# A change to a kernel

A Trainium2 kernel in raw Bass. Each change is traced through the code before it is run; then its result is given, and at the end why.

## The inputs

From the reference program:

~~~python
kernel_name = 'mk_conv_preact_d2_conv_nchw128_1a9ae1'
~~~

The reference program's inputs, by name, type and shape:

~~~text
x: float32 [16, 128, 64, 64]
L0_conv_g_pos: float32 [3, 128, 128, 3, 3]
L0_conv_g_neg: float32 [3, 128, 128, 3, 3]
L0_conv_bias: float32 [128]
L0_conv_input_factor: float32 []
L0_conv_output_factor: float32 []
L1_conv_Wq: float32 [64, 128]
L1_conv_Wk: float32 [64, 128]
L1_conv_Wv: float32 [64, 128]
L1_conv_B: float32 [64, 64]
L1_conv_Wm: float32 [128, 64]
~~~

## The kernel

This version passes the check below. Parts that the changes do not touch are left out, as marked.

~~~python
from contextlib import ExitStack
import concourse.bass as bass
from concourse import mybir
ALU = mybir.AluOpType
ACT = mybir.ActivationFunctionType
F32 = mybir.dt.float32
F16 = mybir.dt.float16
I16 = mybir.dt.int16
P = 128
B, H, W = 16, 64, 64
NP = 3
IC = 64
GROUP = 4
EPS = 1e-5
ROWS = 16
NG = H // ROWS
PX = ROWS * W
HALF = PX // 2
TILES = ROWS // 4
HPX = 2 * PX
HALVES = 2
STEPS = HALVES * NP
SLOTS = 6 * STEPS
FIRST = 22
CYCLE = 9
RING = 4
# ... lines 27 to 55 left out
WSCALE = 64.0
STEP = 2.0 ** -8
CSCALE = 4.0
PRODUCTS = 6
KAPPA = C * 0.01 / STEP / CSCALE
CLIP = 16.0 / STEP
ROOT = (KAPPA * ALPHA) ** 0.5
def conv_layers_kernel(nc, x, g_pos, g_neg, bias, in_factor, out_factor, Wq, Wk, Wv, Bm, Wm, out):
    x_v = x.rearrange("b c h w -> c b (h w)")
    out_v = out.rearrange("b c h w -> c b (h w)")
    gp_v = g_pos.rearrange("i o c y x -> o i (c y x)")
    gn_v = g_neg.rearrange("i o c y x -> o i (c y x)")
    ctx = ExitStack()
    with ctx:
        def sb(name, shape, dt=F32):
            return ctx.enter_context(nc.sbuf_tensor(name, shape, dt))
        def sem(name):
            return ctx.enter_context(nc.semaphore(name))
        xr = [sb(f"xr{i}", [P, H * W]) for i in range(RING)]
        f = sb("f", [P, H + 2, W])
        T = sb("T", [P, 2, 3, H // 4, 2, W], F16)
        shared = sb("shared", [P, NP * 4 * 3 * P + 4 * 3 * P])
        y2 = [shared[:, k * PX:(k + 1) * PX] for k in range(2)]
        second = [shared[:, 4 * PX + k * HALF:4 * PX + (k + 1) * HALF] for k in range(4)]
        t32 = sb("t32", [P, 3, TILES, 2, W])
        WH = sb("WH", [P, NP, 3, PRODUCTS, P], F16)
        WL = sb("WL", [P, NP, 3, PRODUCTS, P], F16)
        q16 = [sb(f"q16{i}", [P, PX], I16) for i in range(2)]
        m2 = sb("m2", [P, 2, HALF])
        duo = sb("duo", [P, 3, HALF])
        duo_flat = duo[:, :, :].rearrange("p a n -> p (a n)")
        delta = duo_flat[:, 0:PX].rearrange("p (t k c) -> p t k c", k=4, c=W)
        ab = duo_flat[:, PX:PX + HALF].rearrange("p (t e c) -> p t e c", e=2, c=W)
        uall = sb("uall", [P, NP, HPX], I16)
        u = [uall[:, i, :] for i in range(NP)]
        junk = sb("junk", [P, PX], F16)
        zf = second[3]
        z32 = sb("z32", [P, PX])
        last_t = T[:, :, :, :, :, :].rearrange("p a b c d e -> p (a b c d e)")
        last_f = f[:, :, :].rearrange("p r w -> p (r w)").bitcast(F16)
        def work(name, dt, size):
            first = sb(name, [P, size], dt) if dt == F16 else second[("ek", "ekv", "rec").index(name)]
            half_words = size * (2 if dt == F32 else 1)
            out = [first[:, :] if dt == F16 else first]
            src, at = (last_f, free_f) if name == "rec" else (last_t, free_t)
            for k in range(1, NG):
                piece = src[:, at[0]:at[0] + half_words]
                out.append(piece.bitcast(F32) if dt == F32 else piece)
                at[0] += half_words
            return out
        free_t, free_f = [0], [0]
        zh = work("zh", F16, PX)
        zl = work("zl", F16, PX)
        ek = work("ek", F32, HALF)
        ekv = work("ekv", F32, HALF)
        rec = work("rec", F32, HALF)
        def two(name, shape):
            return [sb(f"{name}{i}", shape) for i in range(2)]
        shift = two("shift", [P, 1])
        moments = [sb(f"moments{i}", [P, 2, NG]) for i in range(2)]
# ... lines 116 to 121 stand in the diff
        gv = two("gv", [P, 1])
        rs = two("rs", [P, 1])
        sc1 = sb("sc1", [P, 1])
        bi1 = sb("bi1", [P, 1])
        bi2 = sb("bi2", [P, 1])
        wqkv = [sb(f"wqkv{i}", [P, 3 * IC], F16) for i in range(2)]
        eb2 = sb("eb2", [P, P])
        wmf = sb("wmf", [P, P])
        ident = sb("ident", [P, P])
        gsum = sb("gsum", [P, P])
        mask = sb("mask", [P, GROUP])
        mask_made = sem("mask_made")
        mhalf = sb("mhalf", [P, 1])
        bcol = sb("bcol", [P, 1])
        inf = sb("inf", [P, 1])
        outf = sb("outf", [P, 1])
        fin = sb("fin", [P, 1])
        CK = P * 9
        gp = xr[2][:, 0:NP * CK]
        gn = xr[3][:, 0:NP * CK]
        U = shared[:, 0:NP * 4 * 3 * P].rearrange("p (i j y c) -> p i j y c", i=NP, j=4, y=3)
        parts = shared[:, NP * 4 * 3 * P:(NP + 1) * 4 * 3 * P].rearrange("p (j y c) -> p j y c", j=4, y=3)
        eye4 = sb("eye4", [P, P])
        wqk_in, wv_in, bm_in, wm_in = (xr[3][:, NP * CK + n * P:NP * CK + (n + 1) * P] for n in range(4))
        A = [ctx.enter_context(nc.psum_tensor(f"A{i}", [P, 2, HALF], F32)) for i in range(2)]
        low_pair = ctx.enter_context(nc.psum_tensor("B", [P, 2, HALF], F32))
        last_pair = ctx.enter_context(nc.psum_tensor("L", [P, 2, HALF], F32))
        L = [last_pair[:, i, :] for i in range(2)]
        banks = [[t[:, 0, :], t[:, 1, :]] for t in (last_pair, A[0], A[1], low_pair)]
        QUART = HALF // 2
        sums = [[t[:, :, at:at + QUART] for at in (0, QUART)] for t in (last_pair, A[0], A[1], low_pair)]
        def by_half(t):
            return t.rearrange("p (r n) -> p r n", n=QUART)
        loaded = [sem(f"loaded{g}") for g in range(NG)]
        stored = [sem(f"stored{g}") for g in range(NG)]
        g_loaded = [sem(f"g_loaded{i}") for i in range(NP)]
        small_loaded = sem("small_loaded")
        factors_loaded = sem("factors_loaded")
        pads_zero = sem("pads_zero")
# ... lines 161 to 172 stand in the diff
        small_turned = sem("small_turned")
        small_high = sem("small_high")
        small_done = sem("small_done")
        low_ready = sem("low_ready")
        mid_ready = sem("mid_ready")
        plus_made = sem("plus_made")
        minus_made = sem("minus_made")
        inner_made = sem("inner_made")
        m2_copied = sem("m2_copied")
        mid_mixed = sem("mid_mixed")
        conv_ready = sem("conv_ready")
        rounded = sem("rounded")
        doubled = sem("doubled")
        clipped = sem("clipped")
        clipped_last = sem("clipped_last")
        summed = sem("summed")
        combined = sem("combined")
# ... lines 190 to 200 left out
        stats_in = [sem("stats_in0"), sem("stats_in1")]
        shifted = [sem("shifted0"), sem("shifted1")]
        passed = [sem("passed0"), sem("passed1")]
# ... lines 204 to 235 left out
        def waits_apart(eng, *waits):
            values = [v if isinstance(v, int) else eng.to_reg(v) for _, v in waits]
            eng.wait_ge(consts_made, 1)
# ... lines 239 to 244 left out
        def tap_weights(i):
            return gp[:, i * CK:(i + 1) * CK].rearrange("p (c y x) -> p x y c", y=3, x=3)
# ... lines 247 to 274 left out
                for k in range(RING):
                    phase(p + k, (2 + k) % RING, (True, True, True, True))
            phase(B - 2, (B - 2) % RING, (True, True, True, True))
            phase(B - 1, (B - 1) % RING, (True, True, True, False))
            phase(B, B % RING, (True, True, False, False))
        @block.sync
        def _(sp):
            def load(image, m, g):
                cols = slice(g * PX, (g + 1) * PX)
                sp.dma_start(xr[m][:, cols].rearrange("p (a n) -> p a n", a=1),
                             x_v[:, bass.ds(image, 1), cols]).then_inc(loaded[g], 16)
            def store(image, m, k):
                if isinstance(image, int) and image == B - 1:
                    sp.wait_ge(second_done, k + 1)
                else:
                    sp.wait_ge(y_added[k % 2], nth(image, 32, 16 * (k // 2) + 15))
                cols = slice(k * PX, (k + 1) * PX)
# ... lines 292 to 304 stand in the diff
            sp.dma_start(wqk_in[IC:P, :], Wk).then_inc(small_loaded, 16)
            sp.dma_start(wv_in[0:IC, :], Wv).then_inc(small_loaded, 16)
            sp.wait_ge(zeroed, 1)
            sp.dma_start(bm_in[0:IC, 0:IC], Bm).then_inc(small_loaded, 16)
# ... lines 309 to 314 stand in the diff
            def phase(p, m, images):
                prev2, prev, cur, nxt = images
                if prev2:
                    for k in range(1, NG):
                        store(p - 2, (m + 2) % RING, k)
                if isinstance(p, int) and p == 0:
# ... lines 321 to 328 stand in the diff
                        sp.wait_ge(stats_in[0], nth(p + 1, NG, g))
                        if prev2:
                            sp.wait_ge(stored[g], nth(p, 16, 15, 2))
                        load(p + 2, (m + 2) % RING, g)
                if prev and cur:
                    store(p - 1, (m + 3) % RING, 0)
                if not cur:
                    for k in range(NG):
                        store(p - 1, (m + 3) % RING, k)
            phases(sp, phase)
            for k in range(NG):
                sp.wait_ge(stored[k], 16 * B)
        @block.tensor
        def _(pe):
            def turn_weights(i, y):
                if y == 0:
                    pe.wait_ge(sums_made, i + 1)
                d = tap_weights(i)
# ... lines 347 to 350 left out
                for j in range(PRODUCTS):
                    src = d[:, 0 if j == 0 else 2, y, :] if j in (0, 5) else U[:, i, j - 1, y, :]
                    last = nc.tensor.matmul(bank[:, j * P:(j + 1) * P], src,
# ... lines 354 to 374 left out
            def middle(p, parity, n, j, images):
                prev2, prev, cur, nxt = images
                h, i = divmod(n, NP)
                if j == 2:
                    if i == 0:
                        pe.wait_ge(th_ready, nth(p, NP * NG, NP * (2 * h + 2) - 1))
# ... lines 381 to 397 left out
            def outer(p, parity, n, j):
                h, i = divmod(n, NP)
# ... lines 400 to 408 left out
            def project(bank, cols, w, parts=range(3), crossed=False):
                high, low = (t[:, cols * IC:(cols + 1) * IC] for t in wqkv)
                for m in parts:
                    lhsT, rhs = ((high, zh[w]), (low, zh[w]), (high, zl[w]))[m]
                    for h in range(2):
                        src = rhs[:, h * HALF:(h + 1) * HALF]
                        out = bank[h * IC:(h + 1) * IC, :]
                        if crossed:
                            src = rhs.rearrange("p (r c n) -> p c r n", r=2, n=QUART)[:, h]
                            out = by_half(out)
                        last = nc.tensor.matmul(out, lhsT, src, start=m == 0, stop=m == 2, skip_group_check=True)
# ... lines 420 to 438 left out
            def numerator_denominator(image, k, w):
                waits_apart(pe, (ekv_ready, nth(image, NG, k)))
                for out, src in zip(sums[w], (ek[w], ekv[w])):
                    for c in range(2):
                        for r in range(2):
                            rows = slice(r * IC, (r + 1) * IC)
                            last = nc.tensor.matmul(out[c * IC:(c + 1) * IC, r, :], eb2[rows, rows],
                                                    src[rows, c * QUART:(c + 1) * QUART], start=True, stop=True)
# ... lines 447 to 450 left out
            def mix(image, k, w):
                pe.wait_ge(o_ready, nth(image, NG, k))
                for h in range(2):
                    half = slice(h * IC, (h + 1) * IC)
                    last = nc.tensor.matmul(banks[w][h], wmf[half, :], rec[w][half, :], start=True, stop=True)
                last.then_inc(mix_ready, 1)
            def second_layer(image, c):
                k, at = divmod(c, CYCLE)
                if at == L2_PE[0]:
                    keys_values(image, k, 0)
                if at == L2_PE[1]:
                    numerator_denominator(image, k, 0)
                if at == L2_PE[2]:
                    queries(image, k, 0)
                if at == L2_PE[3]:
# ... lines 466 to 504 left out
            pe.wait_ge(consts_made, 1)
# ... lines 506 to 510 left out
        def _(act):
            def high_weights(i):
                for y in range(3):
                    n = 3 * i + y
                    act.wait_ge(w_turned, n + 1)
                    nc.scalar.copy(WH[:, i, y, :, :].rearrange("p j o -> p (j o)"), turned(n)).then_inc(w_high, 1)
            def small_weights():
                act.wait_ge(small_turned, 1)
                nc.scalar.activation(wqkv[0][:, :], L[0][:, 0:3 * IC], ACT.Identity, scale=WSCALE)
                nc.scalar.activation(wmf[:, :], L[1][:, P:2 * P], ACT.Identity, scale=WSCALE).then_inc(small_high, 1)
# ... lines 521 to 524 left out
            def level(image, m, q):
                if q == 0:
                    act.wait_ge(scale_ready, nth(image, 1, 0))
                b = q % 2
                if not (isinstance(image, int) and image == 0 and q < 2):
                    act.wait_ge(f_ready, nth(image, NG, q - 2))
                nc.scalar.activation(q16[b][:, :], xr[m][:, q * PX:(q + 1) * PX], ACT.Identity,
                                     bias=bi1[:, :], scale=sc1[:, :]).then_inc(leveled, 1)
            def cubic(image, q):
                b = q % 2
                act.wait_ge(quantised, nth(image, NG, q))
                if not (isinstance(image, int) and image == 0):
                    act.wait_ge(t_ready, nth(image, NG, min(q + 1, NG - 1), 1))
                nc.scalar.activation(f_rows(q), integers(q), ACT.Square, scale=ROOT
                                     ).then_inc(squared, 1)
            def rows_high(image, parity, g):
                act.wait_ge(t_ready, nth(image, NG, g))
                if not (isinstance(image, int) and image == 0):
                    act.wait_ge(conv_ready, nth(image, STEPS, NP * (g // 2 + 1) - 1, 1))
# ... lines 544 to 549 stand in the diff
                        act.wait_ge(spread[which], nth(image, 1, 0, 1))
                    nc.scalar.activation(shift[which][:, :], src[:, 0:1], ACT.Identity, scale=-1.0
                                         ).then_inc(shifted[which], 1)
                    act.wait_ge(shifted[which], nth(image, 1, 0))
                if before:
                    act.wait_ge(stats_in[before[0]], nth(before[1], NG, before[2]))
                for k, func in enumerate((ACT.Identity, ACT.Square)):
                    if k:
                        act.wait_ge(passed[which], nth(image, NG, q))
                    nc.scalar.activation(junk[:, :], src[:, q * PX:(q + 1) * PX], func, bias=shift[which][:, :],
                                         accum_out=moments[which][:, k, q:q + 1]
                                         ).then_inc(stats_in[which] if k else passed[which], 1)
            def stats_x(image, m, q, before):
                act.wait_ge(loaded[q], nth(image, 16, 15))
                channel_stats(0, xr[m], image, q, before)
            def stats_x1(image, m, q, before):
                act.wait_ge(first_done, nth(image, HALVES, q // 2))
                channel_stats(1, xr[m], image, q, before)
# ... lines 568 to 572 left out
            def adc_round(p, n, first):
                h, i = divmod(n, NP)
# ... lines 575 to 579 left out
            def double(p, h):
                act.wait_ge(rounded, nth(p, STEPS, NP * h))
                act.wait_ge(inner_made, nth(p, STEPS, NP * h))
                nc.scalar.activation(u[0], u[0], ACT.Identity, scale=2.0).then_inc(doubled, 1)
            def add_bias(p, m, h):
                xh = xr[m][:, h * HPX:(h + 1) * HPX]
                nc.scalar.activation(xh, xh, ACT.Identity, bias=bcol[:, :]).then_inc(biased, 1)
            def z_high(image, m, k, w):
                if k == 0:
                    act.wait_ge(z_scale, nth(image, 1, 0))
                nc.scalar.activation(zh[w], xr[m][:, k * PX:(k + 1) * PX], ACT.Identity,
                                     bias=bi2[:, :], scale=rs[1][:, :]).then_inc(zh_ready, 1)
            def z_split(image, m, k):
# ... lines 593 to 596 left out
                nc.scalar.activation(z32[:, :], xr[m][:, k * PX:(k + 1) * PX], ACT.Identity,
                                     bias=bi2[:, :], scale=rs[1][:, :]).then_inc(z_made, 1)
# ... lines 599 to 602 left out
            def exponent(image, k, w):
                act.wait_ge(kv_ready, nth(image, NG, k))
                nc.scalar.activation(ek[w], banks[w][0], ACT.Exp, scale=1.0 / WSCALE).then_inc(exp_ready, 1)
            def guess(image, k, w):
# ... lines 607 to 609 left out
                nc.scalar.activation(rec[w], ek[w], ACT.Exp, scale=-1.0).then_inc(guess_ready, 1)
            def evict(image, k):
# ... lines 612 to 614 left out
                nc.scalar.activation(y2[k % 2].rearrange("p (r c n) -> p c r n", r=2, n=QUART),
                                     last_pair[:, :, :].rearrange("p c (r n) -> p c r n", r=2), ACT.Identity,
                                     scale=1.0 / WSCALE).then_inc(evicted, 1)
            def second_layer(image, m, c):
                k, at = divmod(c, CYCLE)
                if at == L2_ACT[3]:
                    evict(image, k)
                if at == L2_ACT[0]:
                    exponent(image, k, 0)
                if at == L2_ACT[1]:
                    guess(image, k, 0)
                if at == L2_ACT[2] and k < NG - 1:
                    z_split(image, m, k + 1)
            def phase(p, m, images):
# ... lines 629 to 631 left out
                for slot in range(SLOTS):
# ... lines 633 to 652 left out
                    if first and slot in (3, 9):
                        high_weights(1 + slot // 9)
                    if first and slot == 14:
                        small_weights()
                    if nxt and slot in X_STATS:
                        q = X_STATS.index(slot)
                        stats_x(p + 1, after, q, (0, p + 1, q - 1) if q else (1, p - 1, 1) if prev else (0, p, 3))
# ... lines 660 to 667 left out
                        double(p, DOUBLE.index(slot))
                    if cur and slot in BIAS:
                        add_bias(p, m, BIAS.index(slot))
                    if cur and slot in HIGH[2:]:
                        rows_high(p, m % 2, HIGH.index(slot))
                    if nxt and slot in LEVEL:
                        level(p + 1, after, LEVEL.index(slot))
                    if nxt and slot in SQUARE:
                        cubic(p + 1, SQUARE.index(slot))
                    if nxt and slot in HIGH[:2]:
                        rows_high(p + 1, 1 - m % 2, HIGH.index(slot))
                if not cur and prev:
                    for k in range(NG):
                        z_high(p - 1, before, k, k)
                    for k in range(NG):
                        exponent(p - 1, k, k)
                        if k:
# ... lines 685 to 702 stand in the diff
        @block.vector
        def _(dve):
# ... lines 705 to 720 stand in the diff
                    ).then_inc(parts_made, 1)
                dve.wait_ge(parts_made, made + 3)
# ... lines 723 to 728 stand in the diff
            def low_weights(i, y):
                n = 3 * i + y
                dve.wait_ge(w_high, n + 1)
                nc.vector.scalar_tensor_tensor(out=WL[:, i, y, :, :].rearrange("p j o -> p (j o)"),
                                               in0=turned(n), scalar=1.0,
                                               in1=WH[:, i, y, :, :].rearrange("p j o -> p (j o)"),
                                               op0=ALU.mult, op1=ALU.subtract).then_inc(w_done, 1)
            def small_low():
                dve.wait_ge(b_exp, 2)
                dve.wait_ge(small_high, 1)
                nc.vector.tensor_scalar(fin[:, :], outf[:, :], 2.0 * STEP, None, ALU.mult)
# ... lines 740 to 745 stand in the diff
                dve.wait_ge(passed[which], nth(image, NG, NG - 1))
                nc.vector.tensor_reduce(total[which][:, :], moments[which][:, :, :], mybir.AxisListType.X, ALU.add
                                        ).then_inc(totalled[which], 1)
                dve.wait_ge(totalled[which], nth(image, 1, 0))
                nc.vector.tensor_scalar(mean[which][:, :], total[which][:, 0:1], 1.0 / N, None, ALU.mult
                                        ).then_inc(averaged[which], 1)
                dve.wait_ge(averaged[which], nth(image, 2, 0))
                nc.vector.scalar_tensor_tensor(out=gin[which][:, GROUP:GROUP + 1], in0=total[which][:, 0:1],
                                               scalar=mean[which][:, :], in1=total[which][:, 1:2],
                                               op0=ALU.mult, op1=ALU.subtract)
                nc.vector.tensor_scalar(chan[which][:, :], mean[which][:, :], shift[which][:, :], None, ALU.subtract
                                        ).then_inc(averaged[which], 1)
                dve.wait_ge(averaged[which], nth(image, 2, 1))
                nc.vector.tensor_scalar(gin[which][:, 0:GROUP], mask[:, :], chan[which][:, :], None, ALU.mult
                                        ).then_inc(spread[which], 1)
            def group_moments(which, image):
                sums = low_pair[:, which, :]
                dve.wait_ge(grouped[which], nth(image, 1, 0))
                nc.vector.bn_stats(gst[which][:, :], sums[:, 0:GROUP]).then_inc(gstats[which], 1)
                waits_apart(dve, (gstats[which], nth(image, 1, 0)))
                nc.vector.bn_aggr(gmv[which][:, :], gst[which][:, :]).then_inc(gmean[which], 1)
                dve.wait_ge(gmean[which], nth(image, 1, 0))
                nc.vector.tensor_scalar(gv[which][:, :], sums[:, GROUP:GROUP + 1], -1.0 / (GROUP * H * W),
                                        gmv[which][:, 1:2], ALU.mult, ALU.add).then_inc(gvar[which], 1)
            def quantise(image, q):
                dve.wait_ge(leveled, nth(image, NG, q))
                nc.vector.tensor_scalar(integers(q), q16[q % 2][:, :], LEVELS, -LEVELS, ALU.min, ALU.max
                                        ).then_inc(quantised, 1)
            def cubic_f(image, q):
                dve.wait_ge(squared, nth(image, NG, q))
                nc.vector.scalar_tensor_tensor(out=f_rows(q), in0=f_rows(q), scalar=KAPPA, in1=integers(q),
                                               op0=ALU.add, op1=ALU.mult).then_inc(f_ready, 1)
# ... lines 778 to 782 left out
            def transform(image, g, mixed):
                dve.wait_ge(f_ready, nth(image, NG, min(g + 1, NG - 1)))
                if not (isinstance(image, int) and image == 0 and g == 0):
                    dve.wait_ge(th_ready, nth(image, NP * NG, NP * g - 1))
# ... lines 787 to 789 left out
                at = g * ROWS
                flat = duo_flat[:, 0:PX].rearrange("p (k w) -> p k w", w=W)
                nc.vector.tensor_tensor(flat, f[:, at + 2:at + 2 + ROWS, :], f[:, at:at + ROWS, :], ALU.subtract
                                        ).then_inc(delta_made, 1)
                mid = f[:, at + 1:at + 1 + ROWS, :].rearrange("p (t r) w -> p t (r w)", r=4)
                nc.vector.scalar_tensor_tensor(out=ab.rearrange("p t e w -> p t (e w)"),
                                               in0=mid[:, :, 0:2 * W], scalar=-4.0, in1=mid[:, :, 2 * W:4 * W],
                                               op0=ALU.mult, op1=ALU.add).then_inc(ab_made, 1)
                dve.wait_ge(delta_made, nth(image, NG, g))
                nc.vector.scalar_tensor_tensor(out=t32[:, 0].rearrange("p t e w -> p t (e w)"),
                                               in0=delta[:, :, 0:2].rearrange("p t e w -> p t (e w)"), scalar=-4.0,
                                               in1=delta[:, :, 2:4].rearrange("p t e w -> p t (e w)"),
                                               op0=ALU.mult, op1=ALU.add)
                for e, c in ((0, 2.0), (1, -2.0)):
                    nc.vector.scalar_tensor_tensor(out=t32[:, 1, :, e, :], in0=delta[:, :, 1], scalar=c,
                                                   in1=delta[:, :, 2], op0=ALU.mult, op1=ALU.add)
                dve.wait_ge(ab_made, nth(image, NG, g))
                nc.vector.tensor_tensor(t32[:, 2, :, 0, :], ab[:, :, 1, :], ab[:, :, 0, :], ALU.add)
                nc.vector.tensor_tensor(t32[:, 2, :, 1, :], ab[:, :, 1, :], ab[:, :, 0, :], ALU.subtract
                                        ).then_inc(t_ready, 1)
            def mix_middle(p, n, images):
                prev2, prev, cur, nxt = images
                h, i = divmod(n, NP)
# ... lines 813 to 823 left out
                for g, slot in enumerate(TRANSFORM):
# ... lines 825 to 833 left out
                nc.vector.tensor_tensor(minus, near, m2[:, 0, :], ALU.subtract)
                nc.vector.tensor_tensor(plus, far, m2[:, 1, :], ALU.add).then_inc(plus_made, 1)
                dve.wait_ge(plus_made, nth(p, STEPS, n))
                nc.vector.tensor_tensor(near, near, m2[:, 0, :], ALU.add)
                nc.vector.tensor_tensor(far, far, m2[:, 1, :], ALU.subtract).then_inc(minus_made, 1)
                dve.wait_ge(minus_made, nth(p, STEPS, n))
                nc.vector.scalar_tensor_tensor(out=rows[:, :, 2], in0=tiles(plus), scalar=4.0, in1=tiles(near),
                                               op0=ALU.mult, op1=ALU.add)
                nc.vector.scalar_tensor_tensor(out=rows[:, :, 1], in0=tiles(far), scalar=2.0, in1=tiles(minus),
                                               op0=ALU.mult, op1=ALU.add).then_inc(inner_made, 1)
                dve.wait_ge(inner_made, nth(p, STEPS, n))
                nc.vector.tensor_tensor(near, near, plus, ALU.add)
                nc.vector.scalar_tensor_tensor(out=far, in0=far, scalar=8.0, in1=minus, op0=ALU.mult, op1=ALU.add
                                               ).then_inc(mid_mixed, 1)
            def combine_planes(p, h):
                dve.wait_ge(doubled, nth(p, HALVES, h))
                nc.vector.tensor_scalar(u[0], u[0], 2.0 * CLIP, -2.0 * CLIP, ALU.min, ALU.max).then_inc(clipped, 1)
                dve.wait_ge(rounded, nth(p, STEPS, NP * h + 1))
                dve.wait_ge(inner_made, nth(p, STEPS, NP * h + 1))
                nc.vector.tensor_scalar(u[1], u[1], CLIP, -CLIP, ALU.min, ALU.max).then_inc(clipped, 1)
                dve.wait_ge(clipped, nth(p, 2 * HALVES, 2 * h + 1))
                nc.vector.tensor_tensor(u[1], u[0], u[1], ALU.add).then_inc(summed, 1)
            def first_residual(p, m, h):
                xh = xr[m][:, h * HPX:(h + 1) * HPX]
                dve.wait_ge(rounded, nth(p, STEPS, NP * h + 2))
                dve.wait_ge(inner_made, nth(p, STEPS, NP * h + 2))
# ... lines 860 to 862 left out
                nc.vector.tensor_tensor(u[1], u[1], u[2], ALU.add).then_inc(combined, 1)
                dve.wait_ge(combined, nth(p, HALVES, h))
                dve.wait_ge(biased, nth(p, HALVES, h))
                nc.vector.scalar_tensor_tensor(out=xh, in0=u[1], scalar=fin[:, :], in1=xh, op0=ALU.mult, op1=ALU.add
                                               ).then_inc(first_done, 1)
            def weighted_values(image, k, w):
                dve.wait_ge(exp_ready, nth(image, NG, k))
                nc.vector.scalar_tensor_tensor(out=ekv[w], in0=banks[w][1], scalar=1.0 / WSCALE, in1=ek[w],
                                               op0=ALU.mult, op1=ALU.mult).then_inc(ekv_ready, 1)
            def ratio(image, k, w):
                dve.wait_ge(guess_ready, nth(image, NG, k))
                nc.vector.tensor_tensor(sums[w][0], sums[w][0], by_half(rec[w]), ALU.mult).then_inc(rec_ready, 1)
                dve.wait_ge(rec_ready, nth(image, NG, k))
                nc.vector.scalar_tensor_tensor(out=by_half(rec[w]), in0=sums[w][0], scalar=2.0, in1=by_half(rec[w]),
                                               op0=ALU.subtract, op1=ALU.mult).then_inc(refined, 1)
                dve.wait_ge(refined, nth(image, NG, k))
                nc.vector.tensor_tensor(by_half(rec[w]), sums[w][1], by_half(rec[w]), ALU.mult).then_inc(ratio_ready, 1)
            def gate(image, k, w):
                dve.wait_ge(q_ready, nth(image, NG, k))
                dve.wait_ge(ratio_ready, nth(image, NG, k))
                nc.vector.scalar_tensor_tensor(out=rec[w], in0=banks[w][0], scalar=-1.0 / WSCALE, in1=rec[w],
                                               op0=ALU.mult, op1=ALU.mult).then_inc(o_ready, 1)
            def second_residual(image, m, k, w):
                dve.wait_ge(mix_ready, nth(image, NG, k))
                for h in range(2):
                    xh = xr[m][:, k * PX:(k + 1) * PX].rearrange("p (r c n) -> p c r n", r=2, n=QUART)[:, h]
                    last = nc.vector.scalar_tensor_tensor(out=xh, in0=by_half(banks[w][h]), scalar=1.0 / WSCALE,
                                                          in1=xh, op0=ALU.mult, op1=ALU.add)
                last.then_inc(second_done, 1)
            def last_z_low(image, m, k):
                z32 = (t32[:, :, :, :, :].rearrange("p j t e w -> p (j t e w)")[:, 0:PX],
                       duo_flat[:, 0:PX])[k // 2]
                dve.wait_ge(z_scale, nth(image, 1, 0))
                nc.vector.tensor_scalar(z32, xr[m][:, k * PX:(k + 1) * PX], rs[1][:, :], bi2[:, :],
                                        ALU.mult, ALU.add).then_inc(last_zf, 1)
                dve.wait_ge(last_zf, k // 2 + 1)
                dve.wait_ge(zh_ready, nth(image, NG, k))
                nc.vector.tensor_tensor(zl[k], z32, zh[k], ALU.subtract).then_inc(last_zl, 1)
            def second_layer(image, m, c):
                k, at = divmod(c, CYCLE)
                if at == L2_DVE[0]:
                    weighted_values(image, k, 0)
                if at == L2_DVE[1]:
                    ratio(image, k, 0)
                if at == L2_DVE[2]:
                    gate(image, k, 0)
            def phase(p, m, images):
# ... lines 910 to 912 left out
                for slot in range(SLOTS):
                    n, place = divmod(slot, 6)
                    if first and slot == 0:
                        quantise(0, 3)
                    if first and slot == 1:
                        cubic_f(0, 3)
# ... lines 919 to 952 left out
                    if nxt and slot in QUANTISE:
                        quantise(p + 1, QUANTISE.index(slot))
                    if nxt and slot in CUBIC:
                        cubic_f(p + 1, CUBIC.index(slot))
# ... lines 957 to 959 left out
                    for k in (0, 2):
                        last_z_low(p - 1, before, k)
                    weighted_values(p - 1, 0, 0)
                    weighted_values(p - 1, 1, 1)
                    for k in range(NG):
                        ratio(p - 1, k, k)
                        if k < NG - 2:
                            weighted_values(p - 1, k + 2, k + 2)
                        if k:
                            gate(p - 1, k - 1, k - 1)
                    gate(p - 1, NG - 1, NG - 1)
                    for k in range(NG):
                        second_residual(p - 1, before, k, k)
            nc.vector.memset(bm_in, 0.0).then_inc(zeroed, 1)
            nc.vector.memset(eb2[:, :], 0.0).then_inc(zeroed, 1)
            for r in (0, H + 1):
                nc.vector.memset(f[:, r, :], 0.0).then_inc(pads_zero, 1)
# ... lines 977 to 997 stand in the diff
        @block.gpsimd
        def _(pool):
            c = const_step
            nc.gpsimd.memset(ident[:, :], 0.0).then_inc(c, 1)
            pool.wait_ge(c, 1)
            nc.gpsimd.affine_select(out=ident[:, :], in_=ident[:, :], compare_op=ALU.not_equal, fill=1.0,
                                    base=0, pattern=[[-1, P]], channel_multiplier=1).then_inc(c, 1)
            nc.gpsimd.memset(gsum[:, :], 1.0).then_inc(c, 1)
            pool.wait_ge(c, 2)
            nc.gpsimd.tensor_scalar(eye4[:, :], ident[:, :], CSCALE, None, ALU.mult).then_inc(c, 1)
            gs = gsum[:, :].rearrange("p (b j) -> p b j", j=GROUP)
            pool.wait_ge(c, 4)
            nc.gpsimd.affine_select(out=gs, in_=gs, compare_op=ALU.is_ge, fill=0.0, base=0,
                                    pattern=[[-GROUP, P // GROUP], [0, GROUP]], channel_multiplier=1).then_inc(c, 1)
            pool.wait_ge(c, 5)
            nc.gpsimd.affine_select(out=gs, in_=gs, compare_op=ALU.is_ge, fill=0.0, base=GROUP - 1,
                                    pattern=[[GROUP, P // GROUP], [0, GROUP]], channel_multiplier=-1).then_inc(c, 1)
            pool.wait_ge(c, 6)
            nc.gpsimd.memset(mhalf[:, :], -0.5).then_inc(consts_made, 1)
            pool.wait_ge(consts_made, 1)
            pool.wait_ge(mask_made, 1)
            def weight_difference(i):
                pool.wait_ge(g_loaded[i], 32)
                gi = gp[:, i * CK:(i + 1) * CK]
                nc.gpsimd.tensor_tensor(gi, gi, gn[:, i * CK:(i + 1) * CK], ALU.subtract).then_inc(w_diff, 1)
            def inverse_std(which, image):
                s = pool_step[which]
                waits_apart(pool, (gvar[which], nth(image, 1, 0)))
                nc.gpsimd.tensor_scalar(rs[which][:, :], gv[which][:, :], EPS, None, ALU.add).then_inc(s, 1)
                pool.wait_ge(s, nth(image, 2, 0))
                nc.gpsimd.tensor_tensor(rs[which][:, :], rs[which][:, :], mhalf[:, :], ALU.pow).then_inc(s, 1)
            def scale_x(image):
# ... lines 1030 to 1035 left out
                nc.gpsimd.tensor_tensor(sc1[:, :], rs[0][:, :], inf[:, :], ALU.mult).then_inc(scale_made, 1)
                waits_apart(pool, (scale_made, nth(image, 1, 0)))
                nc.gpsimd.tensor_scalar(bi1[:, :], gmv[0][:, 0:1], sc1[:, :], -1.0, ALU.mult, ALU.mult
                                        ).then_inc(scale_ready, 1)
            def scale_z(image):
                inverse_std(1, image)
                waits_apart(pool, (pool_step[1], nth(image, 2, 1)))
                nc.gpsimd.tensor_scalar(bi2[:, :], gmv[1][:, 0:1], rs[1][:, :], -1.0, ALU.mult, ALU.mult
                                        ).then_inc(z_scale, 1)
            def z_rest(image, k):
                for h in range(2):
                    cols = slice(h * HALF, (h + 1) * HALF)
                    waits_apart(pool, (zh_ready, nth(image, NG, k)))
                    nc.gpsimd.tensor_tensor(zl[0][:, cols], z32[:, cols], zh[0][:, cols], ALU.subtract
                                            ).then_inc(zl_ready, 1)
            def z_low(image, m, k, w):
                for h in range(2):
# ... lines 1053 to 1058 left out
                    nc.gpsimd.tensor_scalar(zf, xr[m][:, c * HALF:(c + 1) * HALF], rs[1][:, :],
                                            bi2[:, :], ALU.mult, ALU.add).then_inc(zf_ready, 1)
                    pool.wait_ge(zf_ready, done + 1)
                    pool.wait_ge(zh_ready, nth(image, NG, k))
                    cols = slice(h * HALF, (h + 1) * HALF)
                    nc.gpsimd.tensor_tensor(zl[w][:, cols], zf, zh[w][:, cols], ALU.subtract
                                            ).then_inc(zl_ready, 1)
            def rows_low(image, parity, g):
                for pair in range(3):
                    waits_apart(pool, (th_ready, nth(image, NP * NG, NP * g + pair)))
                    high, low = (T[:, part, pair, g * TILES:(g + 1) * TILES, :, :]
                                 .rearrange("p t e w -> p (t e w)") for part in range(2))
                    last = nc.gpsimd.tensor_tensor(low, t32[:, pair, :, :, :].rearrange("p t e w -> p (t e w)"),
                                                   high, ALU.subtract)
                last.then_inc(tl_ready, 1)
            def add_mix(image, m, k):
                waits_apart(pool, (evicted, nth(image, NG, k)))
                nc.gpsimd.dma_start(xr[m][:, k * PX:(k + 1) * PX], y2[k % 2], accum_op=ALU.add
                                    ).then_inc(y_added[k % 2], 16)
            def second_layer(image, m, c):
                k, at = divmod(c, CYCLE)
                if at == L2_POOL[0] and k < NG - 1:
                    z_rest(image, k + 1)
                if at == L2_POOL[1]:
                    add_mix(image, m, k)
            def phase(p, m, images):
# ... lines 1085 to 1087 left out
                    late, soon = second_places(p, slot)
                    if prev2:
                        for c in late:
                            second_layer(p - 2, two_before, c)
                    if prev and cur and slot == FIRST - 1:
                        z_rest(p - 1, 0)
                    if prev and cur:
                        for c in soon:
                            second_layer(p - 1, before, c)
                    if cur and slot in LOW[2:]:
                        rows_low(p, m % 2, LOW.index(slot))
                    if nxt and slot in LOW[:2]:
                        rows_low(p + 1, 1 - m % 2, LOW.index(slot))
                    if nxt and slot == X_MOMENTS:
                        scale_x(p + 1)
                    if prev and slot == X1_MOMENTS:
                        scale_z(p - 1)
# ... lines 1105 to 1114 stand in the diff
        "L1_conv_Wq", "L1_conv_Wk", "L1_conv_Wv", "L1_conv_B", "L1_conv_Wm"]
_OUT = ((B, P, H, W), "float32")
def kernel(**inputs):
    import numpy as _np
    import concourse.bacc as _bacc
    from concourse import mybir as _mybir
    from concourse.bass_utils import run_bass_kernel_spmd as _run
    nc = _bacc.Bacc("TRN2", target_bir_lowering=False, num_devices=1)
    arrays, args = {}, []
    for name in _INS:
        a = _np.atleast_1d(_np.ascontiguousarray(inputs[name]))
        arrays[f"in_{name}_dram"] = a
        args.append(nc.dram_tensor(f"in_{name}_dram", a.shape, _mybir.dt.from_np(a.dtype), kind="ExternalInput").ap())
    shape, dtype = _OUT
    args.append(nc.dram_tensor("out_0_dram", shape, _mybir.dt.from_np(_np.dtype(dtype)), kind="ExternalOutput").ap())
    conv_layers_kernel(nc, *args)
    r = _run(nc, [arrays], core_ids=[0])
    return r.results[0]["out_0_dram"]
~~~

## The check

Each version is built for the chip and then run in the instruction-level simulator with its race detector on. The run must end, and the outputs must be finite and agree with the reference within bounds. A version can fail by a data race, a semaphore race, a deadlock, NaN or inf, wrong values, a read of memory that it has not written, or a refusal by the build. The simulator fills memory that was never written with NaN and refuses most reads of bytes that still belong to an earlier tile.

## Change 1, to the kernel above

~~~diff
--- before.py
+++ after.py
@@ -116,6 +116,9 @@
         total = two("total", [P, 2])
         mean = two("mean", [P, 1])
         chan = two("chan", [P, 1])
+        hst = sb("hst", [P, NG, 6])
+        hmv = sb("hmv", [P, 2])
+        hch = sb("hch", [P, 1])
         gin = two("gin", [P, GROUP + 1])
         gst = two("gst", [P, 6])
         gmv = two("gmv", [P, 2])
@@ -161,12 +164,14 @@
         consts_made = sem("consts_made")
         factor_scaled = sem("factor_scaled")
         const_step = sem("const_step")
-        w_diff0 = sem("w_diff0")
         w_diff = sem("w_diff")
         w_turned = sem("w_turned")
         w_high = sem("w_high")
         w_done = sem("w_done")
         parts_made = sem("parts_made")
+        first_parts = sem("first_parts")
+        head_stats = sem("head_stats")
+        head_moments = sem("head_moments")
         sums_made = sem("sums_made")
         zeroed = sem("zeroed")
         b_exp = sem("b_exp")
@@ -292,13 +297,14 @@
                 sp.dma_start(out_v[:, bass.ds(image, 1), cols],
                              xr[m][:, cols].rearrange("p (a n) -> p a n", a=1)
                              ).then_inc(stored[k], 16)
-            load(0, 0, 0)
+            for g in range(NG):
+                load(0, 0, g)
+            for t, src in ((gp, gp_v), (gn, gn_v)):
+                sp.dma_start(t[:, 0:CK], src[:, 0, :]).then_inc(g_loaded[0], 16)
             sp.dma_start(inf[:, :], in_factor.partition_broadcast(P)).then_inc(factors_loaded, 16)
             sp.dma_start(bcol[:, :], bias.rearrange("(c a) -> c a", a=1)).then_inc(factors_loaded, 16)
             sp.dma_start(outf[:, :], out_factor.partition_broadcast(P)).then_inc(factors_loaded, 16)
-            for g in range(1, NG):
-                load(0, 0, g)
-            for i in range(NP):
+            for i in range(1, NP):
                 sp.dma_start(gp[:, i * CK:(i + 1) * CK], gp_v[:, i, :]).then_inc(g_loaded[i], 16)
                 sp.dma_start(gn[:, i * CK:(i + 1) * CK], gn_v[:, i, :]).then_inc(g_loaded[i], 16)
             sp.dma_start(wqk_in[0:IC, :], Wq).then_inc(small_loaded, 16)
@@ -309,6 +315,7 @@
             sp.dma_start(bm_in[IC:P, IC:P], Bm).then_inc(small_loaded, 16)
             sp.dma_start(wm_in[:, 0:IC], Wm).then_inc(small_loaded, 16)
             sp.dma_start(wm_in[:, IC:P], Wm).then_inc(small_loaded, 16)
+            sp.wait_ge(head_stats, NG)
             for g in range(NG):
                 sp.wait_ge(stats_in[0], g + 1)
                 load(1, 1, g)
@@ -321,8 +328,7 @@
                     sp.wait_ge(w_turned, 9)
                     sp.wait_ge(sums_made, NP)
                 if isinstance(p, int) and p == 1:
-                    sp.wait_ge(w_diff0, 1)
-                    sp.wait_ge(w_diff, NP - 1)
+                    sp.wait_ge(w_diff, NP)
                     sp.wait_ge(small_turned, 1)
                 if nxt and not (isinstance(p, int) and p + 2 >= B):
                     for g in range(NG):
@@ -544,6 +550,25 @@
                 for pair in range(3):
                     nc.scalar.copy(T[:, 0, pair, g * TILES:(g + 1) * TILES, :, :], t32[:, pair]
                                    ).then_inc(th_ready, 1)
+            def head_stats_x(q):
+                act.wait_ge(loaded[q], 16)
+                if q == 0:
+                    nc.scalar.activation(shift[0][:, :], xr[0][:, 0:1], ACT.Identity, scale=-1.0).then_inc(shifted[0], 1)
+                    act.wait_ge(shifted[0], 1)
+                else:
+                    act.wait_ge(stats_in[0], q)
+                for k, func in enumerate((ACT.Identity, ACT.Square)):
+                    if k:
+                        act.wait_ge(passed[0], q + 2)
+                    nc.scalar.activation(junk[:, :], xr[0][:, q * PX:(q + 1) * PX], func, bias=shift[0][:, :],
+                                         accum_out=moments[0][:, k, q:q + 1]
+                                         ).then_inc(stats_in[0] if k else passed[0], 2)
+            def first_scaled():
+                d = tap_weights(0)
+                act.wait_ge(w_diff, 1)
+                for k in range(2):
+                    nc.scalar.activation(parts[:, k], d[:, 1 + k], ACT.Identity, scale=-CSCALE / 6
+                                         ).then_inc(first_parts, 1)
             def channel_stats(which, src, image, q, before):
                 if q == 0:
                     if not (isinstance(image, int) and image == 0):
@@ -685,18 +710,19 @@
                             guess(p - 1, k - 1, k - 1)
                     guess(p - 1, NG - 1, NG - 1)
             nc.scalar.preload_act_table_set("natural_log_exp_and_others")
+            act.wait_ge(consts_made, 1)
+            head_stats_x(0)
+            head_stats_x(2)
             act.wait_ge(factors_loaded, 16 * 3)
             nc.scalar.activation(inf[:, :], inf[:, :], ACT.Identity, scale=LEVELS).then_inc(factor_scaled, 1)
-            act.wait_ge(consts_made, 1)
-            for q in range(NG):
-                stats_x(0, 0, q, (0, 0, q - 1) if q else ())
+            first_scaled()
             level(0, 0, 0)
             level(0, 0, 1)
             cubic(0, 0)
             cubic(0, 1)
-            high_weights(0)
             level(0, 0, 2)
             cubic(0, 2)
+            high_weights(0)
             rows_high(0, 0, 0)
             rows_high(0, 0, 1)
             phases(act, phase)
@@ -705,16 +731,16 @@
             def weight_sums(i):
                 d = tap_weights(i)
                 half, right, left, far = (parts[:, k] for k in range(4))
+                dve.wait_ge(w_diff, i + 1)
+                made = 4 * i - 2
+                stt = nc.vector.scalar_tensor_tensor
                 if i:
-                    dve.wait_ge(w_diff, i)
                     dve.wait_ge(sums_made, i)
+                    nc.vector.tensor_scalar(half, d[:, 1], -CSCALE / 6, None, ALU.mult).then_inc(parts_made, 1)
+                    nc.vector.tensor_scalar(right, d[:, 2], -CSCALE / 6, None, ALU.mult).then_inc(parts_made, 1)
+                    dve.wait_ge(parts_made, made + 2)
                 else:
-                    dve.wait_ge(w_diff0, 1)
-                made = 4 * i
-                stt = nc.vector.scalar_tensor_tensor
-                nc.vector.tensor_scalar(half, d[:, 1], -CSCALE / 6, None, ALU.mult).then_inc(parts_made, 1)
-                nc.vector.tensor_scalar(right, d[:, 2], -CSCALE / 6, None, ALU.mult).then_inc(parts_made, 1)
-                dve.wait_ge(parts_made, made + 2)
+                    dve.wait_ge(first_parts, 2)
                 stt(out=left, in0=d[:, 0], scalar=-CSCALE / 6, in1=right, op0=ALU.mult, op1=ALU.add
                     ).then_inc(parts_made, 1)
                 stt(out=far, in0=d[:, 0], scalar=CSCALE / 24, in1=right, op0=ALU.mult, op1=ALU.subtract
@@ -723,6 +749,8 @@
                 nc.vector.tensor_tensor(U[:, i, 0], left, half, ALU.add)
                 nc.vector.tensor_tensor(U[:, i, 1], left, half, ALU.subtract)
                 dve.wait_ge(parts_made, made + 4)
+                if not i:
+                    quantise(0, 0)
                 stt(out=U[:, i, 2], in0=half, scalar=-0.5, in1=far, op0=ALU.mult, op1=ALU.add)
                 stt(out=U[:, i, 3], in0=half, scalar=0.5, in1=far, op0=ALU.mult, op1=ALU.add
                     ).then_inc(sums_made, 1)
@@ -740,6 +768,26 @@
                 nc.vector.scalar_tensor_tensor(out=wqkv[1][:, :], in0=L[0][:, 0:3 * IC], scalar=WSCALE,
                                                in1=wqkv[0][:, :], op0=ALU.mult, op1=ALU.subtract
                                                ).then_inc(small_done, 1)
+            def head_sums():
+                count = 2.0 * PX
+                nc.vector.memset(moments[0][:, :, 3], 0.0).then_inc(head_moments, 1)
+                for i, q in enumerate((1, 3)):
+                    dve.wait_ge(loaded[q], 16)
+                    for h in range(2):
+                        at = q * PX + h * HALF
+                        nc.vector.bn_stats(hst[:, 2 * i + h, :], xr[0][:, at:at + HALF]).then_inc(head_stats, 1)
+                dve.wait_ge(head_stats, NG)
+                nc.vector.bn_aggr(hmv[:, :], hst[:, :, :].rearrange("p a b -> p (a b)")).then_inc(head_stats, 1)
+                dve.wait_ge(head_stats, NG + 1)
+                dve.wait_ge(shifted[0], 1)
+                nc.vector.tensor_scalar(hch[:, :], hmv[:, 0:1], shift[0][:, :], None, ALU.add).then_inc(head_stats, 1)
+                dve.wait_ge(head_stats, NG + 2)
+                nc.vector.tensor_scalar(moments[0][:, 0, 1:2], hch[:, :], count, None, ALU.mult).then_inc(head_moments, 1)
+                nc.vector.scalar_tensor_tensor(out=hmv[:, 0:1], in0=hch[:, :], scalar=hch[:, :], in1=hmv[:, 1:2],
+                                               op0=ALU.mult, op1=ALU.add).then_inc(head_stats, 1)
+                dve.wait_ge(head_stats, NG + 3)
+                nc.vector.tensor_scalar(moments[0][:, 1, 1:2], hmv[:, 0:1], count, None, ALU.mult).then_inc(head_moments, 1)
+                dve.wait_ge(head_moments, 3)
             def spread_stats(which, image):
                 N = float(H * W)
                 dve.wait_ge(stats_in[which], nth(image, NG, NG - 1))
@@ -977,21 +1025,19 @@
             dve.wait_ge(const_step, 2)
             nc.vector.tensor_reduce(mask[:, :], ident[:, :].rearrange("p (b j) -> p j b", j=GROUP),
                                     mybir.AxisListType.X, ALU.add).then_inc(mask_made, 1)
+            head_sums()
             spread_stats(0, 0)
             group_moments(0, 0)
-            dve.wait_ge(g_loaded[0], 32)
-            nc.vector.tensor_tensor(gp[:, 0:CK], gp[:, 0:CK], gn[:, 0:CK], ALU.subtract).then_inc(w_diff0, 1)
             weight_sums(0)
-            quantise(0, 0)
             quantise(0, 1)
             cubic_f(0, 0)
             cubic_f(0, 1)
             dve.wait_ge(pads_zero, 2)
             quantise(0, 2)
             transform(0, 0, ())
+            cubic_f(0, 2)
             for y in range(3):
                 low_weights(0, y)
-            cubic_f(0, 2)
             transform(0, 1, ())
             weight_sums(1)
             phases(dve, phase)
@@ -1105,10 +1151,11 @@
                 if not cur:
                     for k in (1, 3):
                         z_low(p - 1, before, k, k)
+            weight_difference(0)
             weight_difference(1)
-            weight_difference(2)
             scale_x(0)
             rows_low(0, 0, 0)
+            weight_difference(2)
             rows_low(0, 0, 1)
             phases(pool, phase)
 _INS = ["x", "L0_conv_g_pos", "L0_conv_g_neg", "L0_conv_bias", "L0_conv_input_factor", "L0_conv_output_factor",
~~~

### Trace

1. The hunks, in order.
 - New SBUF `hst` [P,4,6], `hmv` [P,2] and `hch` [P,1].
 - Semaphore `w_diff0` goes; `first_parts`, `head_stats` and `head_moments` come.
 - SP loads all of image 0 first, then weight plane 0, the factors and planes 1 and 2.
 - SP gains `sp.wait_ge(head_stats, NG)` before `load(1, 1, g)`; phase 1 waits `w_diff` at NP.
 - ACT gains `head_stats_x` (quarters 0 and 2, increments of 2) and `first_scaled` (`parts[:, 0:2]`); its prologue is reordered.
 - DVE `weight_sums` gets a new `made`, `first_parts` and an inner `quantise(0, 0)`; `head_sums` covers quarters 1 and 3.
 - DVE prologue: `cubic_f(0, 2)` moves ahead of `low_weights`.
 - Pool takes `weight_difference(0)`, and plane 2 moves after `rows_low(0, 0, 0)`.

2. Space. The new tensors add 96 + 8 + 4 = 108 bytes per partition. The large printed tensors come to about 205.6 KB (decimal) and small ones to some hundreds of bytes, against about 213 KB usable per the Trainium skill's SBUF page. The margin is near 7 KB, so the growth fits. Semaphores grow by two net.

3. ACT counts. `head_stats_x(0)`: `shifted[0]` reaches 1 and is waited on. The Identity pass takes `passed[0]` to 2, the wait is `q + 2` = 2, and Square takes `stats_in[0]` to 2. `head_stats_x(2)`: the wait is `stats_in[0]` >= 2, `passed[0]` goes to 4 with a wait at 4, and `stats_in[0]` goes to 4. This is the total that four single increments gave, so `spread_stats(0, 0)` (4 and 4) and image 1's `nth(1, ...)` values still match. The writes of `junk` are chained by those waits.

4. Could image 1's load meet a wait meant for image 0? Both images raise `loaded[g]`. ACT waits on `loaded[0]` and `loaded[2]` at 16, DVE on `loaded[1]` and `loaded[3]`. SP first waits `head_stats` >= 4, reached only after the last of four `bn_stats`, so DVE's waits are past. For g = 0 it needs `stats_in[0]` >= 1, so ACT has passed `loaded[0]`; for g = 2 it needs 3, reached only at 4, so `loaded[2]` is past. No wait of image 0 is left open.

5. `head_sums` values. The memset writes `moments[0][:, :, 3]`; `head_moments` = 1. Slots 0 to 3 of `hst` are filled by four 512-element halves, then `head_stats` = 4 is waited on. `bn_aggr` gives mean and variance over 2048 elements, and `count` = 2.0 * 1024 = 2048. With shift = -x0, `hch` = mean + shift. Column 1 gets count * hch, and count * (hch² + var). That is the sum and sum of squares of the shifted data for two quarters; column 3 being zero completes the reduction over four columns.

6. `head_sums` order. The Trainium skill's VectorE page warns that same-engine reads after writes need a semaphore. `hmv` is read after `head_stats` >= 5, `hch` after 6, and the overwritten `hmv[:, 0:1]` after 7. The overwrite comes after the first read of `hmv[:, 0:1]` was waited out at 6. `shift[0]` is waited for through `shifted[0]`. The final `head_moments` >= 3 covers the memset and both writes before `tensor_reduce`. ACT writes columns 0 and 2, DVE 1 and 3: distinct words. The memset is strided across ACT's words but names only elements 3 and 7.

7. ACT no longer waits on `loaded[1]` or `loaded[3]`; can `level(0, 0, 1)` read an unlanded quarter? `level` starts with `scale_ready`, which Pool raises in `scale_x(0)` after `gvar[0]`, raised by DVE after `head_sums` waited for both loads. The chain orders the read. Image 1's later write of `moments[0]` column 1 waits for `spread[0]` in `channel_stats`, after DVE's reduction.

8. Weight plane 0. Both DMAs raise `g_loaded[0]` to 32 and Pool subtracts in place, raising `w_diff` to 1. `first_scaled` waits for it, then writes `parts[:, 0]` from `d[:, 1]` and `parts[:, 1]` from `d[:, 2]` with -CSCALE/6: exactly the old half and right. DVE waits for `first_parts` >= 2 and `w_diff` >= 1. For plane 1, `sums_made` >= 1 precedes the rewriting of parts, and the ACT writes are already behind `first_parts`.

9. `parts_made`. Plane 0: made = -2, left and far bring 1 and 2, waits at 1 and 2. Plane 1: made = 2, half and right reach 4, wait 4, then 5 and 6, waits 5 and 6. Plane 2: made = 6, the waits run 8, 9, 10 and the increments end at 10. Each wait names its own producer.

10. Deadlock at the inner `quantise(0, 0)`? It waits for `leveled` >= 1. ACT reaches `level(0, 0, 0)` after `first_scaled`, which needs only Pool's plane 0. Pool then does plane 1 (a DMA wait) and `scale_x(0)`, whose statistics DVE already made in `group_moments(0, 0)`. `factor_scaled` comes before `first_scaled` on ACT. DVE waits on nothing that depends on its own later work. Before this, `consts_made` is raised ahead of Pool's `mask_made` wait, and DVE makes the mask ahead of `head_sums`.

11. The moved cubic. ACT: `cubic(0, 1)`, `level(0, 0, 2)` (needs `f_ready` >= 1), `cubic(0, 2)`, `high_weights(0)`. DVE: `cubic_f(0, 0)`, `cubic_f(0, 1)`, `quantise(0, 2)`, `transform(0, 0)`, `cubic_f(0, 2)`, `low_weights`. `cubic(0, 2)` needs `quantised` >= 3, and `cubic_f(0, 2)` needs `squared` >= 3; neither waits for weights. `low_weights(0, y)` then needs `w_high`, which ACT reaches next. `transform(0, 0)` reads f rows 0 to 17, and `cubic(0, 2)` writes rows of quarter 2, so they are disjoint. The PE turning order and its bank waits are partly left out but unchanged.

12. Pool tail. `weight_sums(1)` needs `w_diff` >= 2, made before `scale_x`. Plane 2's `w_diff` = 3 comes after `rows_low(0, 0, 0)`, which needs `th_ready` from ACT after `high_weights(0)`; that needs only plane 0's sums. DVE's `transform(0, 1)` needs `th_ready` >= 3 and the lower part of quarter 0, both before plane 2's step. The refill of xr[2] waits `w_turned` 9 and `sums_made` 3, after ACT's reads of `gp`; the refill of xr[3] waits `w_diff` 3.

13. Forecast. The riskiest new access is the shared `moments[0]` with the split `loaded` waits; `head_moments` >= 3 and `sp.wait_ge(head_stats, NG)` close it. What remains is the builder's or detector's treatment of increments of 2 and strided words, on which no printed line points to a fault. The version is expected to pass.

Verdict before the run: it passes the check (chance of passing: 86 in 100).

### Result

The version passed the check. It also gave the right result on a Trainium2 chip.

## Why change 1 passed

A near version failed with a semaphore race:

~~~text
SemaphoreRace: SP (I-76) increments semaphore 102:loaded1 from 16 to 32 and is not ordered after DVE (I-9242)'s wait for it >= 16, which can be met by SP (I-53) (incremented it to 16) and also by this update: on hardware the wait may pass after either.
~~~

From that version to this one:

~~~diff
--- before.py
+++ after.py
@@ -316,4 +316,5 @@
             sp.dma_start(wm_in[:, 0:IC], Wm).then_inc(small_loaded, 16)
             sp.dma_start(wm_in[:, IC:P], Wm).then_inc(small_loaded, 16)
+            sp.wait_ge(head_stats, NG)
             for g in range(NG):
                 sp.wait_ge(stats_in[0], g + 1)
~~~

The change splits image 0's statistics: ACT sums quarters 0 and 2, and DVE's `head_sums` takes 1 and 3 behind `dve.wait_ge(loaded[q], 16)`. SP's `load(1, 1, g)` raises the same `loaded[g]` from 16 to 32. Its printed guard, `sp.wait_ge(stats_in[0], g + 1)`, is fed only by ACT, whose `head_stats_x` no longer looks at `loaded[1]` or `loaded[3]`, so it shows nothing of DVE's progress.

The added `sp.wait_ge(head_stats, NG)` closes this. `head_stats` reaches 4 only when all four `bn_stats` are done, which lie behind both DVE waits.

The near version lacks exactly that line. Its message names the pair: SP (I-76) takes `loaded1` from 16 to 32 unordered with DVE (I-9242)'s wait for 16, which SP (I-53) was meant to meet. The message reports an increment ordered neither after the wait nor after the increment meant to meet it.

The DMA page of the Trainium skill gives the chip's side: with two DMAs in flight on one semaphore, one's engine completions can fill the other's count, so DVE could read quarter 1 before it landed. No chip run of the near version is given. The columns of `moments[0]` that DVE writes are guarded separately, by `dve.wait_ge(head_moments, 3)` before `spread_stats`.

The trace in hindsight. The forecast was right. Step 4 decided it: it asked whether image 1's load could meet image 0's wait, and closed it with `head_stats` >= 4 for DVE and `stats_in[0]` for ACT; the near version confirms that reason for `loaded[1]`.

Both ordering claims of step 10 hold in the code: Pool needs plane 1's DMA, DVE's finished statistics and ACT's `factor_scaled` before `scale_ready`, and `consts_made` is raised ahead of Pool's `mask_made` wait. The recounted values of steps 3, 5 and 9 hold too (4 and 4; 2048; 2, 6, 10).

Steps 11 and 12 leaned partly on left-out lines: `f_rows`, `turned` and the PE's turning order. The pass settles in the simulator the doubt about increments of 2 and strided columns.

To carry over. When part of a load's readers moves to another engine, check that the next DMA raising the same semaphore is ordered after the new reader's wait or after the increments that wait counts, since the old engine's progress count no longer covers it.
